# Embedding lookup, pairwise dot products and a three-layer MLP score

A Trainium2 kernel in raw Bass, and a series of changes to it. Each change is traced through the code, then its result is given.

The kernel scores 512 samples in four tiles of 128, following one Python list `STEPS` that PE, VectorE and ScalarE walk in the same order. Most embedding rows are gathered by indirect DMA into `rows` and turned by PE; ten 1000-row tables are instead found, five of them from a later column on, by one-hot matmuls, for which VectorE and ScalarE write 0/1 marks from spread ids. Both kinds of step pass through a ring of PSUM banks, and ScalarE copies each result into `rowsT`, counted by `taken`. PE then forms 27 × 27 products per sample in `gram_ps`, VectorE and ScalarE pick the pairs out of `gram`, and PE runs the three MLP layers through the two banks of `chain`. Counting semaphores order reuse between engines: `taken` for ring banks, `marks_used` for mark buffers, `turned` for gathered rows.

## The inputs

The reference program's inputs, by name, type and shape:

~~~text
dense_ctx: float32 [512, 16]
ids: int32 [512, 27]
tbl_0: float32 [1250, 128]
tbl_1: float32 [1000, 128]
tbl_2: float32 [1000, 128]
tbl_3: float32 [1250, 128]
tbl_4: float32 [12500, 128]
tbl_5: float32 [12500, 128]
tbl_6: float32 [1250, 128]
tbl_7: float32 [125000, 128]
tbl_8: float32 [1000, 128]
tbl_9: float32 [12500, 128]
tbl_10: float32 [1250, 128]
tbl_11: float32 [1250, 128]
tbl_12: float32 [1000, 128]
tbl_13: float32 [1250, 128]
tbl_14: float32 [12500, 128]
tbl_15: float32 [1000, 128]
tbl_16: float32 [12500, 128]
tbl_17: float32 [1000, 128]
tbl_18: float32 [1000, 128]
tbl_19: float32 [1250, 128]
tbl_20: float32 [1250, 128]
tbl_21: float32 [12500, 128]
tbl_22: float32 [1000, 128]
tbl_23: float32 [1000, 128]
tbl_24: float32 [1250, 128]
tbl_25: float32 [1000, 128]
tbl_26: float32 [12500, 128]
W_top1: float32 [367, 512]
b_top1: float32 [512]
W_top2: float32 [512, 256]
b_top2: float32 [256]
W_top3: float32 [256, 1]
~~~

## The kernel

This version passes the check below.

~~~python
from contextlib import ExitStack
import concourse.bass as bass
from concourse import mybir
F32 = mybir.dt.float32
F32R = mybir.dt.float32r
I32 = mybir.dt.int32
ALU = mybir.AluOpType
ACT = mybir.ActivationFunctionType
B, F, D = 512, 27, 128
DENSE, H1, H2 = 16, 512, 256
P = 128
STRIP = 32
BANK = 512
M1, M2 = H1 // P, H2 // P
TILES = [(b, P) for b in range(0, B, P)]
ROWS, ROWS_EACH = 1000, 8
TP = ROWS // ROWS_EACH
TP_EVEN = TP // 16 * 16
FOUND = [(1, 0), (2, 0), (8, 0), (12, 0), (15, 0), (17, 128), (18, 128), (22, 128), (23, 128), (25, 256)]
JOBS = [(s0, B - s0) for _, s0 in FOUND]
NEEDED = [len([1 for s0, _ in JOBS if s0 <= b0]) for b0, _ in TILES]
MARK_SIZE = 1024
def chunks(n):
    return 1 << (MARK_SIZE // n).bit_length() - 1
UNITS = [(j, c, c + chunks(n)) for j, (_, n) in enumerate(JOBS) for c in range(0, ROWS_EACH, chunks(n))]
BY_ACT = [u for u in UNITS if u[0] < NEEDED[0] and u[2] == ROWS_EACH]
BY_DVE = [u for u in UNITS if u not in BY_ACT]
MARK_BUFS, RAW_BUFS, SPLIT_BUFS, ROW_BUFS = 5, 3, 3, 2
def units_of(j):
    return [u for u in UNITS if u[0] == j]
def through(units, j):
    return len([u for u in units if u[0] <= j])
PLACES = [f for f in range(F) if f not in [x for x, _ in FOUND]] + [f for f, _ in FOUND[::-1]]
def place_of(j):
    return F - 1 - j
N_GATHERED = [F - n for n in NEEDED]
SLOTS = max(N_GATHERED)
AT_ID = [sum(N_GATHERED[:i]) for i in range(len(TILES))]
PER_BANK = BANK // P
GROUPS = [[range(g, min(g + PER_BANK, ng)) for g in range(0, ng, PER_BANK)] for ng in N_GATHERED]
TURN_BANKS = 2
K_STEPS = (F - 1) // 2
PAIRS = F * K_STEPS
BLOCKS = -(-(PAIRS + DENSE) // P)
PAIRS_IN = [min(P, PAIRS - c * P) for c in range(BLOCKS)]
K_IN = [min(P, PAIRS + DENSE - c * P) for c in range(BLOCKS)]
DENSE_AT = PAIRS_IN[-1]
PART_BLOCKS = [[0], list(range(1, BLOCKS))]
EARLY = P // K_STEPS + 1
WARM = 10
def steps():
    turns = [[("turn", i, g) for g in range(len(GROUPS[i]))] for i in range(len(TILES))]
    order = []
    first = NEEDED[0]
    for j in range(first):
        order += [("find", j), turns[0].pop(0)]
    order += turns[0]
    for i in range(len(TILES)):
        t = turns[i + 1] if i + 1 < len(TILES) else []
        lo, hi = NEEDED[i], NEEDED[min(i + 1, len(TILES) - 1)]
        cut = [lo + (hi - lo) * x // 3 for x in range(4)]
        f = [[("find", j) for j in range(cut[x], cut[x + 1])] for x in range(3)]
        l2 = [("l2", i - 1)] if 0 < i < len(TILES) - 1 else []
        l3 = [("l3", i - 1)] if i else []
        if i + 1 < len(TILES):
            order += [("gram", i, 0)] + t[:1] + [("gram", i, 1)] + l2 + f[0] + l3
        else:
            order += [("gram", i, 0)] + l3 + [("gram", i, 1)]
        if i + 1 == len(TILES):
            order += [("warm", WARM)]
        order += [("pairs", i, 0)] + t[1:2] + [("pairs", i, 1)] + t[2:3] + f[1]
        if i + 2 < len(TILES):
            order += t[3:4] + f[2] + t[4:] + [("l1", i)]
        else:
            order += [("l1", i)] + t[3:4] + [("l2", i)] + t[4:]
    order += [("l3", i)]
    return order
STEPS = steps()
RING = [s for s in STEPS if s[0] in ("find", "turn")]
TURNS = [s for s in STEPS if s[0] == "turn"]
def marks_order():
    made, used, before = 0, 0, []
    for s in STEPS:
        n = min(len(UNITS), used + MARK_BUFS)
        before.append(UNITS[made:n])
        made = max(made, n)
        if s[0] == "find":
            used += len(units_of(s[1]))
    return before
def build(nc, ids, found_ids, tables, w1, w2, small, denseT, out):
    ctx = ExitStack()
    with ctx:
        def sb(name, shape, dt=F32):
            return ctx.enter_context(nc.sbuf_tensor(name, shape, dt))
        def pb(name, shape):
            return ctx.enter_context(nc.psum_tensor(name, shape, F32))
        def sem(name):
            return ctx.enter_context(nc.semaphore(name))
        ids_sb = sb("ids_sb", [P, sum(N_GATHERED)], I32)
        rows = sb("rows", [P, ROW_BUFS, SLOTS, D])
        rowsT = sb("rowsT", [P, B * F])
        rowsT_f = rowsT[:, :].rearrange("p (b f) -> p f b", f=F)
        raw = sb("raw", [TP, RAW_BUFS, ROWS_EACH * D])
        high = sb("high", [TP, SPLIT_BUFS, ROWS_EACH * D], F32R)
        low = sb("low", [TP, SPLIT_BUFS, ROWS_EACH * D], F32R)
        fids = sb("fids", [len(FOUND), B], I32)
        fids_r = sb("fids_r", [len(FOUND), B], F32R)
        pick = sb("pick", [len(FOUND), len(FOUND), P], F32R)
        row_no_i = sb("row_no_i", [P, ROWS_EACH], I32)
        row_no = sb("row_no", [P, ROWS_EACH])
        away = sb("away", [TP, MARK_SIZE])
        marks = sb("marks", [TP, MARK_BUFS, MARK_SIZE], F32R)
        gram = sb("gram", [P, F + K_STEPS, STRIP])
        pairs = sb("pairs", [P, F, K_STEPS])
        pairs_flat = pairs[:, :, :].rearrange("p a k -> p (a k)")
        zT = sb("zT", [P, BLOCKS, B])
        w1_sb = sb("w1_sb", [P, BLOCKS, H1])
        w2_sb = sb("w2_sb", [P, M1, H2])
        small_sb = sb("small_sb", [P, M1 + M2 + M2])
        b1_sb, b2_sb, w3_sb = small_sb[:, 0:M1], small_sb[:, M1:M1 + M2], small_sb[:, M1 + M2:]
        h1T = sb("h1T", [P, M1, P])
        h2T = sb("h2T", [P, M2, P])
        y_sb = sb("y_sb", [1, B])
        ident = sb("ident", [P, P])
        turn_ps = pb("turn_ps", [P, TURN_BANKS, BANK])
        ids_ps = pb("ids_ps", [P, 2, BANK])
        gram_ps = pb("gram_ps", [P, STRIP, STRIP])
        chain = pb("chain", [P, 2, BANK])
        ids_in = sem("ids_in")
        fids_in = sem("fids_in")
        raw_in = [sem(f"raw_in{r}") for r in range(RAW_BUFS)]
        w1_in = sem("w1_in")
        w2_in = sem("w2_in")
        small_in = sem("small_in")
        dense_in = sem("dense_in")
        ident_zero = sem("ident_zero")
        ident_ready = sem("ident_ready")
        row_no_made = sem("row_no_made")
        row_no_ready = sem("row_no_ready")
        pad_ready = sem("pad_ready")
        pick_ready = sem("pick_ready")
        fids_ready = sem("fids_ready")
        row_in = [[sem(f"row_in{r}_{s}") for s in range(SLOTS)] for r in range(ROW_BUFS)]
        high_ready = sem("high_ready")
        low_ready = sem("low_ready")
        spread = sem("spread")
        marked = sem("marked")
        marked_too = sem("marked_too")
        away_ready = sem("away_ready")
        marks_used = sem("marks_used")
        turned = sem("turned")
        taken = sem("taken")
        products = sem("products")
        regrouped = sem("regrouped")
        repeated = sem("repeated")
        early_ready = sem("early_ready")
        late_ready = sem("late_ready")
        paired = sem("paired")
        z_ready = sem("z_ready")
        l1_done = sem("l1_done")
        h1_ready = sem("h1_ready")
        l2_done = sem("l2_done")
        h2_ready = sem("h2_ready")
        l3_done = sem("l3_done")
        y_ready = sem("y_ready")
        out_done = sem("out_done")
        def mark_of(unit, c):
            n = JOBS[unit[0]][1]
            return marks[:, UNITS.index(unit) % MARK_BUFS, (c - unit[1]) * n:(c - unit[1] + 1) * n]
        def marks_of(unit):
            j, c0, c1 = unit
            return marks[:, UNITS.index(unit) % MARK_BUFS, 0:(c1 - c0) * JOBS[j][1]].rearrange(
                "p (c b) -> p c b", c=c1 - c0)
        def window(n, a0, a1):
            flat = gram[0:n, :, :].rearrange("p j i -> p (j i)")
            start = flat[:, (a0 + 1) * STRIP + a0:]
            return bass.AP(start.tensor, start.offset,
                           [list(start.ap[0]), [STRIP + 1, a1 - a0], [STRIP, K_STEPS]])
        block = ctx.enter_context(nc.Block())
        @block.sync
        def _(sp):
            sp.dma_start(ids_sb[:, :], ids).then_inc(ids_in, 16)
            sp.dma_start(fids[:, :], found_ids).then_inc(fids_in, 16)
            for k, (f, _) in enumerate(FOUND):
                if k >= RAW_BUFS:
                    sp.wait_ge(low_ready, k - RAW_BUFS + 1)
                whole = tables[f].rearrange("(p r) d -> p (r d)", r=ROWS_EACH)
                for p0, p1 in ((0, TP_EVEN), (TP_EVEN, TP)):
                    sp.dma_start(raw[p0:p1, k % RAW_BUFS, :], whole[p0:p1, :]).then_inc(raw_in[k % RAW_BUFS], 16)
                if k == 1:
                    sp.dma_start(small_sb[:, :], small).then_inc(small_in, 16)
            sp.dma_start(zT[DENSE_AT:DENSE_AT + DENSE, BLOCKS - 1, :], denseT).then_inc(dense_in, 16)
            for c in range(BLOCKS):
                sp.dma_start(w1_sb[0:K_IN[c], c, :], w1[c * P:c * P + K_IN[c], :]).then_inc(w1_in, 16)
            sp.dma_start(w2_sb[:, :, :], w2.rearrange("(m p) n -> p m n", p=P)).then_inc(w2_in, 16)
            sp.wait_ge(y_ready, len(TILES))
            sp.dma_start(out, y_sb[:, :]).then_inc(out_done, 16)
            sp.wait_ge(out_done, 16)
        @block.gpsimd
        def _(pool):
            nc.gpsimd.memset(ident[:, :], 0.0).then_inc(ident_zero, 1)
            pool.wait_ge(ident_zero, 1)
            nc.gpsimd.affine_select(out=ident[:, :], in_=ident[:, :], compare_op=ALU.not_equal, fill=1.0,
                                    base=0, pattern=[[-1, P]], channel_multiplier=1).then_inc(ident_ready, 1)
            nc.gpsimd.iota(row_no_i[:, :], pattern=[[1, ROWS_EACH]], base=0,
                           channel_multiplier=ROWS_EACH).then_inc(row_no_made, 1)
            for i, (_, n) in enumerate(TILES):
                if i == 0:
                    pool.wait_ge(ids_in, 16)
                for s in range(N_GATHERED[i]):
                    if i >= ROW_BUFS and s % PER_BANK == 0:
                        pool.wait_ge(turned, TURNS.index(("turn", i - ROW_BUFS, s // PER_BANK)) + 1)
                    nc.gpsimd.indirect_dma_start(
                        out=rows[0:n, i % ROW_BUFS, s, :], out_offset=None, in_=tables[PLACES[s]],
                        in_offset=bass.IndirectOffsetOnAxis(ap=ids_sb[0:n, AT_ID[i] + s:AT_ID[i] + s + 1], axis=0),
                    ).then_inc(row_in[i % ROW_BUFS][s], 16)
        @block.tensor
        def _(pe):
            def use_ring(step):
                e = RING.index(step)
                if e >= TURN_BANKS:
                    pe.wait_ge(taken, e - TURN_BANKS + 1)
                return turn_ps[:, e % TURN_BANKS, :]
            def spread_ids(j):
                b0, n = JOBS[j]
                if j < NEEDED[0]:
                    if j >= 2:
                        pe.wait_ge(away_ready, j - 1)
                    nc.tensor.matmul(chain[:, j % 2, 0:n], pick[:, j, :], fids_r[:, b0:b0 + n],
                                     start=True, stop=True)
                if j >= 2:
                    pe.wait_ge(marked, through(BY_DVE, j - 2))
                nc.tensor.matmul(ids_ps[:, j % 2, 0:n], pick[:, j, :], fids_r[:, b0:b0 + n],
                                 start=True, stop=True).then_inc(spread, 1)
            pe.wait_ge(fids_ready, 1)
            pe.wait_ge(pick_ready, 1)
            spread_ids(0)
            spread_ids(1)
            pe.wait_ge(ident_ready, 1)
            pe.wait_ge(pad_ready, 1)
            in_ring = 0
            for step in STEPS:
                kind, i = step[:2]
                in_ring += kind in ("find", "turn")
                if kind == "find":
                    _, n = JOBS[i]
                    bank = use_ring(step)
                    pe.wait_ge(low_ready, i + 1)
                    for unit in units_of(i):
                        _, c0, c1 = unit
                        if c1 == ROWS_EACH and i + 2 < len(JOBS):
                            spread_ids(i + 2)
                        if unit in BY_ACT:
                            pe.wait_ge(marked_too, BY_ACT.index(unit) + 1)
                        else:
                            pe.wait_ge(marked, BY_DVE.index(unit) + 1)
                        for c in range(c0, c1):
                            for part in (high, low):
                                last = nc.tensor.matmul(
                                    bank[:, 0:n], part[:, i % SPLIT_BUFS, c * D:(c + 1) * D], mark_of(unit, c),
                                    start=c == 0 and part is high, stop=c == ROWS_EACH - 1 and part is low)
                        last.then_inc(marks_used, 1)
                elif kind == "turn":
                    n = TILES[i][1]
                    bank = use_ring(step)
                    for m, s in enumerate(GROUPS[i][step[2]]):
                        pe.wait_ge(row_in[i % ROW_BUFS][s], 16 * (i // ROW_BUFS + 1))
                        last = nc.tensor.transpose(bank[:, m * n:(m + 1) * n],
                                                   rows[0:n, i % ROW_BUFS, s, :], ident[0:n, 0:n])
                    last.then_inc(turned, 1)
                elif kind == "gram":
                    b0, n = TILES[i]
                    half = step[2]
                    if half == 0:
                        pe.wait_ge(taken, in_ring)
                        if i >= 1:
                            pe.wait_ge(regrouped, i)
                    for g in range(half * STRIP // 2, (half + 1) * STRIP // 2):
                        for s in range(n // STRIP):
                            at = (b0 + s * STRIP + g) * F
                            places = rowsT[:, at:at + F]
                            last = nc.tensor.matmul(gram_ps[s * STRIP:s * STRIP + F, g, 0:F], places, places,
                                                    start=True, stop=True)
                    if half == 1:
                        last.then_inc(products, 1)
                elif kind == "pairs":
                    n = TILES[i][1]
                    if step[2] == 0:
                        pe.wait_ge(early_ready, i + 1)
                        if i >= 1:
                            pe.wait_ge(y_ready, i)
                    else:
                        pe.wait_ge(late_ready, i + 1)
                    for c in PART_BLOCKS[step[2]]:
                        last = nc.tensor.transpose(chain[0:PAIRS_IN[c], step[2], c * P:c * P + n],
                                                   pairs_flat[0:n, c * P:c * P + PAIRS_IN[c]],
                                                   ident[0:n, 0:n])
                    last.then_inc(paired, 1)
                elif kind == "l1":
                    b0, n = TILES[i]
                    if i == 0:
                        pe.wait_ge(w1_in, 16 * BLOCKS)
                        pe.wait_ge(dense_in, 16)
                    for m in range(M1):
                        if m >= 2:
                            pe.wait_ge(h1_ready, M1 * i + m - 1)
                        for c in range(BLOCKS):
                            if m == 0 and c < 2:
                                pe.wait_ge(z_ready, 2 * i + c + 1)
                            last = nc.tensor.matmul(chain[:, m % 2, m * P:m * P + n],
                                                    w1_sb[0:K_IN[c], c, m * P:(m + 1) * P],
                                                    zT[0:K_IN[c], c, b0:b0 + n],
                                                    start=c == 0, stop=c == BLOCKS - 1)
                        last.then_inc(l1_done, 1)
                elif kind == "l2":
                    n = TILES[i][1]
                    if i == 0:
                        pe.wait_ge(w2_in, 16)
                    pe.wait_ge(h1_ready, M1 * i + M1 - 1)
                    for m in range(M2):
                        for c in range(M1):
                            if m == 0 and c == M1 - 1:
                                pe.wait_ge(h1_ready, M1 * i + M1)
                            last = nc.tensor.matmul(chain[:, m % 2, m * P:m * P + n],
                                                    w2_sb[:, c, m * P:(m + 1) * P], h1T[:, c, 0:n],
                                                    start=c == 0, stop=c == M1 - 1)
                        last.then_inc(l2_done, 1)
                elif kind == "warm":
                    for _ in range(i):
                        nc.tensor.matmul(ids_ps[:, 0, 0:256], high[:, 0, 0:P], marks[:, 0, 0:256], start=True, stop=True)
                elif kind == "l3":
                    n = TILES[i][1]
                    for c in range(M2):
                        pe.wait_ge(h2_ready, M2 * i + c + 1)
                        last = nc.tensor.matmul(chain[0:1, 0, 0:n], w3_sb[:, c:c + 1], h2T[:, c, 0:n],
                                                start=c == 0, stop=c == M2 - 1)
                    last.then_inc(l3_done, 1)
        @block.vector
        def _(dve):
            nc.vector.memset(gram_ps[:, :, :], 0.0).then_inc(pad_ready, 1)
            dve.wait_ge(ident_ready, 1)
            nc.vector.tensor_copy(pick[:, :, :], ident[0:len(FOUND), 0:len(FOUND)].rearrange("p (k o) -> p k o", o=1)
                                  .to_broadcast([len(FOUND), len(FOUND), P])).then_inc(pick_ready, 1)
            dve.wait_ge(row_no_made, 1)
            nc.vector.tensor_copy(row_no[:, :], row_no_i[:, :]).then_inc(row_no_ready, 1)
            dve.wait_ge(fids_in, 16)
            nc.vector.tensor_copy(fids_r[:, :], fids[:, :]).then_inc(fids_ready, 1)
            dve.wait_ge(row_no_ready, 1)
            def mark(unit):
                j, c0, c1 = unit
                n = JOBS[j][1]
                u = UNITS.index(unit)
                if c0 == 0:
                    dve.wait_ge(spread, j + 1)
                if u >= MARK_BUFS:
                    dve.wait_ge(marks_used, u - MARK_BUFS + 1)
                which = row_no[0:TP, c0:c1].rearrange("p (c o) -> p c o", o=1)
                index = ids_ps[0:TP, j % 2, 0:n].rearrange("p (o b) -> p o b", o=1)
                nc.vector.tensor_tensor(marks_of(unit), index.to_broadcast([TP, c1 - c0, n]),
                                        which.to_broadcast([TP, c1 - c0, n]), ALU.is_equal).then_inc(marked, 1)
                if c0 == 0:
                    dve.wait_ge(high_ready, j + 1)
                    nc.vector.tensor_tensor(low[:, j % SPLIT_BUFS, :], raw[:, j % RAW_BUFS, :],
                                            high[:, j % SPLIT_BUFS, :].bitcast(F32),
                                            ALU.subtract).then_inc(low_ready, 1)
            for (kind, i, *more), units in zip(STEPS, marks_order()):
                for unit in units:
                    if unit in BY_DVE:
                        mark(unit)
                if kind == "gram" and more[0] == 1:
                    n = TILES[i][1]
                    dve.wait_ge(products, i + 1)
                    if i >= 1:
                        dve.wait_ge(late_ready, i)
                    nc.vector.transpose(gram[0:n, 0:F, :], gram_ps[0:n, :, 0:F].rearrange("p s j -> p j s"),
                                        ).then_inc(regrouped, 1)
                    dve.wait_ge(regrouped, i + 1)
                    if i >= 1:
                        dve.wait_ge(paired, 2 * i)
                    nc.vector.tensor_copy(pairs[0:n, 0:EARLY, :], window(n, 0, EARLY)).then_inc(early_ready, 1)
                elif kind == "pairs":
                    b0, n = TILES[i]
                    dve.wait_ge(paired, 2 * i + more[0] + 1)
                    for c in PART_BLOCKS[more[0]]:
                        last = nc.vector.tensor_copy(zT[0:PAIRS_IN[c], c, b0:b0 + n],
                                                     chain[0:PAIRS_IN[c], more[0], c * P:c * P + n])
                    last.then_inc(z_ready, 1)
        @block.scalar
        def _(act):
            def split(k):
                act.wait_ge(raw_in[k % RAW_BUFS], 32 * (k // RAW_BUFS + 1))
                if k >= SPLIT_BUFS:
                    act.wait_ge(marks_used, through(UNITS, k - SPLIT_BUFS))
                nc.scalar.copy(high[:, k % SPLIT_BUFS, :], raw[:, k % RAW_BUFS, :]).then_inc(high_ready, 1)
            def mark(unit):
                j, c0, c1 = unit
                n = JOBS[j][1]
                u = UNITS.index(unit)
                if j == 0:
                    act.wait_ge(row_no_ready, 1)
                act.wait_ge(spread, j + 1)
                if j >= 1:
                    act.wait_ge(marked_too, j)
                for c in range(c0, c1):
                    last = nc.scalar.activation(away[:, (c - c0) * n:(c - c0 + 1) * n], chain[0:TP, j % 2, 0:n],
                                                ACT.Abs, bias=row_no[0:TP, c:c + 1], scale=-1.0)
                last.then_inc(away_ready, 1)
                act.wait_ge(away_ready, j + 1)
                if u >= MARK_BUFS:
                    act.wait_ge(marks_used, u - MARK_BUFS + 1)
                nc.scalar.activation(marks[:, u % MARK_BUFS, 0:(c1 - c0) * n], away[:, 0:(c1 - c0) * n], ACT.Relu,
                                     bias=1.0, scale=-1.0).then_inc(marked_too, 1)
            split(0)
            turns = 0
            for step, units in zip(STEPS, marks_order()):
                kind, i = step[:2]
                for unit in units:
                    if unit[1] == 0 and unit[0] + 1 < len(JOBS):
                        split(unit[0] + 1)
                    if unit in BY_ACT:
                        mark(unit)
                if kind == "find":
                    b0, n = JOBS[i]
                    act.wait_ge(marks_used, through(UNITS, i))
                    nc.scalar.copy(rowsT_f[:, place_of(i), b0:b0 + n],
                                   turn_ps[:, RING.index(step) % TURN_BANKS, 0:n]).then_inc(taken, 1)
                elif kind == "turn":
                    b0, n = TILES[i]
                    group = GROUPS[i][step[2]]
                    turns += 1
                    act.wait_ge(turned, turns)
                    src = turn_ps[:, RING.index(step) % TURN_BANKS, 0:len(group) * n]
                    nc.scalar.copy(rowsT_f[:, group[0]:group[-1] + 1, b0:b0 + n],
                                   src.rearrange("p (f b) -> p f b", b=n)).then_inc(taken, 1)
                elif kind == "gram" and step[2] == 1:
                    n = TILES[i][1]
                    act.wait_ge(regrouped, i + 1)
                    nc.scalar.copy(gram[0:n, F:F + K_STEPS, K_STEPS:F],
                                   gram[0:n, 0:K_STEPS, K_STEPS:F]).then_inc(repeated, 1)
                    act.wait_ge(repeated, i + 1)
                    nc.scalar.copy(pairs[0:n, EARLY:F, :], window(n, EARLY, F)).then_inc(late_ready, 1)
                elif kind == "l1":
                    n = TILES[i][1]
                    if i == 0:
                        act.wait_ge(small_in, 16)
                    for m in range(M1):
                        act.wait_ge(l1_done, M1 * i + m + 1)
                        nc.scalar.activation(h1T[:, m, 0:n], chain[:, m % 2, m * P:m * P + n], ACT.Relu,
                                             bias=b1_sb[:, m:m + 1]).then_inc(h1_ready, 1)
                elif kind == "l2":
                    n = TILES[i][1]
                    for m in range(M2):
                        act.wait_ge(l2_done, M2 * i + m + 1)
                        nc.scalar.activation(h2T[:, m, 0:n], chain[:, m % 2, m * P:m * P + n], ACT.Relu,
                                             bias=b2_sb[:, m:m + 1]).then_inc(h2_ready, 1)
                elif kind == "l3":
                    b0, n = TILES[i]
                    act.wait_ge(l3_done, i + 1)
                    nc.scalar.copy(y_sb[0:1, b0:b0 + n], chain[0:1, 0, 0:n]).then_inc(y_ready, 1)
def kernel(**inputs):
    import concourse.bacc as bacc
    import numpy as np
    from concourse.bass_utils import run_bass_kernel_spmd
    order = []
    for a in range(F):
        for k in range(1, K_STEPS + 1):
            low, high = sorted((PLACES[a], PLACES[(a + k) % F]))
            order.append(high * (high - 1) // 2 + low)
    order += range(PAIRS, PAIRS + DENSE)
    ids = np.asarray(inputs["ids"])
    w1 = np.asarray(inputs["W_top1"])
    b1, b2, w3 = (np.asarray(inputs[n]) for n in ("b_top1", "b_top2", "W_top3"))
    arrays = {
        "ids": np.concatenate([ids[b0:b0 + n, PLACES[:ng]] for (b0, n), ng in zip(TILES, N_GATHERED)], axis=1),
        "found_ids": np.ascontiguousarray(ids[:, [f for f, _ in FOUND]].T),
        **{f"tbl_{f}": np.asarray(inputs[f"tbl_{f}"]) for f in range(F)},
        "w1": np.ascontiguousarray(w1[order]),
        "w2": np.asarray(inputs["W_top2"]),
        "small": np.concatenate([x.reshape(-1, P).T for x in (b1, b2, w3)], axis=1),
        "denseT": np.ascontiguousarray(np.asarray(inputs["dense_ctx"]).T),
    }
    nc = bacc.Bacc("TRN2", target_bir_lowering=False, num_devices=1)
    at = {n: nc.dram_tensor(n, a.shape, mybir.dt.from_np(a.dtype), kind="ExternalInput").ap()
          for n, a in arrays.items()}
    out = nc.dram_tensor("y", (1, B), F32, kind="ExternalOutput").ap()
    build(nc, at["ids"], at["found_ids"], [at[f"tbl_{f}"] for f in range(F)],
          at["w1"], at["w2"], at["small"], at["denseT"], out)
    result = run_bass_kernel_spmd(nc, [arrays], core_ids=[0])
    return result.results[0]["y"].reshape(B, 1)
~~~

## The check

Each version is built for the chip and then run in the instruction-level simulator with its race detector on. The run must end, and the outputs must be finite and agree with the reference within bounds. A version can fail by a data race (a PSUM bank conflict among them), a semaphore race, a deadlock, NaN or inf, wrong values, a read of memory that it has not written, or a refusal by the build. The simulator fills memory that was never written with NaN and refuses most reads of bytes that still belong to an earlier tile.

## Change 1, to the kernel above

~~~diff
--- before.py
+++ after.py
@@ -63,12 +63,12 @@
         l2 = [("l2", i - 1)] if 0 < i < len(TILES) - 1 else []
         l3 = [("l3", i - 1)] if i else []
         if i + 1 < len(TILES):
-            order += [("gram", i, 0)] + t[:1] + [("gram", i, 1)] + l2 + f[0] + l3
+            order += [("gram", i, 0)] + t[:1] + [("gram", i, 1)] + l2 + f[0] + t[1:2] + l3
         else:
             order += [("gram", i, 0)] + l3 + [("gram", i, 1)]
         if i + 1 == len(TILES):
             order += [("warm", WARM)]
-        order += [("pairs", i, 0)] + t[1:2] + [("pairs", i, 1)] + t[2:3] + f[1]
+        order += [("pairs", i, 0)] + t[2:3] + [("pairs", i, 1)] + f[1]
         if i + 2 < len(TILES):
             order += t[3:4] + f[2] + t[4:] + [("l1", i)]
         else:
~~~

The change moves the turn of group t[1] from between the two pairs halves to just before l3, and places t[2] between those halves. Two things are to be checked: whether every turn of a tile still appears in STEPS exactly once and before that tile's gram, and whether the waits on taken, turned, y_ready and early_ready can all be met in the new order on every engine.

For i = 0, 1 and 2 the list `t` holds five turns, and the new lines use `t[:1]`, `t[1:2]`, `t[2:3]`, `t[3:4]` and `t[4:]` once each; at i = 2 the last two come from the `else` branch. `t[1:2]` still follows `f[0]` and `t[2:3]` still precedes `f[1]`, so `RING` and `TURNS` keep their order. All five turns of tile i + 1 stand before `("gram", i + 1, 0)`, whose `pe.wait_ge(taken, in_ring)` counts them.

Ring step e waits for `taken` e - 1, the copy of step e - 2, and ScalarE copies in `RING` order. ScalarE's wait on `turned` counts turns that PE issues in `TURNS` order. PE issues the turn and then `l3`; ScalarE copies the turn, then posts `y_ready` i for `l3`. `("pairs", i, 0)` follows both. VectorE posts `early_ready` i + 1 at `("gram", i, 1)`, after `products` i + 1 from PE's part of the same step and `paired` 2i from an earlier step. Each of these waits points to the same step or an earlier one in `STEPS`, on every engine.

Verdict: it passes the check.

Result: the version passed the check.

## Change 2, to the kernel above

~~~diff
--- before.py
+++ after.py
@@ -16,7 +16,7 @@
 ROWS, ROWS_EACH = 1000, 8
 TP = ROWS // ROWS_EACH
 TP_EVEN = TP // 16 * 16
-FOUND = [(1, 0), (2, 0), (8, 0), (12, 0), (15, 0), (17, 128), (18, 128), (22, 128), (23, 128), (25, 256)]
+FOUND = [(1, 0), (2, 0), (8, 0), (12, 0), (15, 0), (17, 128), (18, 128), (22, 128), (23, 256), (25, 256)]
 JOBS = [(s0, B - s0) for _, s0 in FOUND]
 NEEDED = [len([1 for s0, _ in JOBS if s0 <= b0]) for b0, _ in TILES]
 MARK_SIZE = 1024
~~~

The change makes the ninth FOUND field, table 23, be found for batch columns 256 onward only, so tile 1 gathers its rows instead. Two things are to be checked: whether place_of, PLACES and N_GATHERED still fill every place of rowsT once per tile, and whether the two jobs of 256 columns are marked in marks_order only after a spread_ids that PE can reach.

`FOUND` keeps its field order, so `PLACES` is unchanged: 17 gathered fields, then table 25 at place 17 and table 23 at place 18. `NEEDED` becomes [5, 8, 10, 10] and `N_GATHERED` [22, 19, 17, 17]. Tile 1 gathers places 0 to 18, and `place_of(j)` = 26 - j gives 26 down to 19 for jobs 0 to 7. Job 8 writes place 18 from column 256 on, where tiles 2 and 3 gather only 0 to 16. `cut` is [5, 6, 7, 8], then [8, 8, 9, 10], so finds 8 and 9 precede `("gram", 2, 0)`. Every place is filled once per tile.

Jobs 0 to 7 have four units each, job 8 has units 32 and 33, job 9 has 34 and 35. With five buffers, unit 32 is marked when `used` is 28, after find 6, which ran `spread_ids(8)`. Units 33 to 35 are marked when `used` is 32, after find 7, which ran `spread_ids(9)`. That call waits for `marked` 27, the 32 units of jobs 0 to 7 less ScalarE's five, and VectorE marks those before unit 32. Both spreads are reachable.

Verdict: it passes the check.

Result: the version passed the check.

## Change 3, to the kernel above

~~~diff
--- before.py
+++ after.py
@@ -23,9 +23,11 @@
 def chunks(n):
     return 1 << (MARK_SIZE // n).bit_length() - 1
 UNITS = [(j, c, c + chunks(n)) for j, (_, n) in enumerate(JOBS) for c in range(0, ROWS_EACH, chunks(n))]
-BY_ACT = [u for u in UNITS if u[0] < NEEDED[0] and u[2] == ROWS_EACH]
+HELPED = 4
+BY_ACT = [u for u in UNITS if u[0] < HELPED and u[2] == ROWS_EACH]
 BY_DVE = [u for u in UNITS if u not in BY_ACT]
-MARK_BUFS, RAW_BUFS, SPLIT_BUFS, ROW_BUFS = 5, 3, 3, 2
+MB = 8
+MARK_BUFS, RAW_BUFS, SPLIT_BUFS, ROW_BUFS = MB, 3, 3, 2
 def units_of(j):
     return [u for u in UNITS if u[0] == j]
 def through(units, j):
~~~

The change limits ScalarE's share of the marking to the first four jobs and raises MARK_BUFS from five to eight. Two things are to be checked: whether the write to chain that spread_ids still makes for every job below NEEDED[0] is harmless where HELPED excludes the job, and whether units marked up to eight ahead wait only on spread, high_ready and marks_used counts that can arrive.

`spread_ids(j)` writes `chain[:, j % 2, 0:n]` for j below `NEEDED[0]` = 5, while `BY_ACT` holds the last units of jobs 0 to 3. ScalarE's Abs groups therefore read banks 0, 1, 0, 1 and post `away_ready` four times. Job 4 writes bank 0 after `away_ready` 3, when job 2's read of it has ended. Bank 0 is next written by PE's own `("pairs", 0, 0)`, and the Trainium skill's page "PSUM — Partial Sum Buffer" states that PE's PSUM writes land in issue order. The extra write is harmless, and job 4's last unit is counted at `BY_DVE.index(unit) + 1` = 16.

With k finds done, `used` is 4k and marks reach unit 4k + 7, the end of job k + 1. Its `spread` count k + 2 comes from find k - 1, or before the loop. `marks_used` must reach 4k at most. `high_ready` k + 2 comes from `split(k + 1)`, run at job k's first unit. Job 9's units 36 and 37 enter when `used` is 32 and need `spread` 10 from find 7. All these counts arrive.

Verdict: it passes the check.

Result: the version passed the check.

## Change 4, on top of change 2

~~~diff
--- before.py
+++ after.py
@@ -16,7 +16,7 @@
 ROWS, ROWS_EACH = 1000, 8
 TP = ROWS // ROWS_EACH
 TP_EVEN = TP // 16 * 16
-FOUND = [(1, 0), (2, 0), (8, 0), (12, 0), (15, 0), (17, 128), (18, 128), (22, 128), (23, 256), (25, 256)]
+FOUND = [(1, 0), (2, 0), (8, 0), (12, 0), (15, 128), (17, 128), (18, 128), (22, 128), (23, 256), (25, 256)]
 JOBS = [(s0, B - s0) for _, s0 in FOUND]
 NEEDED = [len([1 for s0, _ in JOBS if s0 <= b0]) for b0, _ in TILES]
 MARK_SIZE = 1024
~~~

The change makes the field of table 15 be found from column 128 onward, so tile 0 gathers it and NEEDED[0] drops to four. Two things are to be checked: whether BY_ACT, spread_ids and the away_ready and marked waits agree on which jobs ScalarE marks, and whether the jobs redistributed over f[0], f[1] and f[2] are all found before the gram that reads them.

`NEEDED` becomes [4, 8, 10, 10]. `BY_ACT` takes jobs below `NEEDED[0]`, so it holds the last units of jobs 0 to 3, and `spread_ids` tests the same bound, so PE writes `chain` for those four. Jobs 2 and 3 wait for `away_ready` 1 and 2 out of four increments. `spread_ids(4)` writes only `ids_ps`, after `marked` 9: twelve units of jobs 0 to 2 less ScalarE's three, all marked by the step before find 2. Find 3 waits for `marked_too` 4, so ScalarE has left `chain` before `("pairs", 0, 0)` writes it. The four pieces agree.

For i = 0 `cut` is [4, 5, 6, 8]: find 4 is in `f[0]`, find 5 in `f[1]`, finds 6 and 7 in `f[2]`, all before `("gram", 1, 0)`. For i = 1 it is [8, 8, 9, 10], so finds 8 and 9 precede `("gram", 2, 0)`. The waits `pe.wait_ge(taken, in_ring)` ask for 10, 19 and 26 copies there. Tile 0 gathers places 0 to 22, and place 22 is table 15, so each gram finds its rows written.

Verdict: it passes the check.

Result: the version passed the check.

## Change 5, on top of change 3

~~~diff
--- before.py
+++ after.py
@@ -49,14 +49,17 @@
 DENSE_AT = PAIRS_IN[-1]
 PART_BLOCKS = [[0], list(range(1, BLOCKS))]
 EARLY = P // K_STEPS + 1
-WARM = 10
+WARM_ROWS = 6
+WARM = 5
+WARM_FIRST = 4
+WARM_SECOND = 5
 def steps():
     turns = [[("turn", i, g) for g in range(len(GROUPS[i]))] for i in range(len(TILES))]
     order = []
     first = NEEDED[0]
     for j in range(first):
         order += [("find", j), turns[0].pop(0)]
-    order += turns[0]
+    order += turns[0][:-1] + turns[0][-1:]
     for i in range(len(TILES)):
         t = turns[i + 1] if i + 1 < len(TILES) else []
         lo, hi = NEEDED[i], NEEDED[min(i + 1, len(TILES) - 1)]
@@ -65,12 +68,12 @@
         l2 = [("l2", i - 1)] if 0 < i < len(TILES) - 1 else []
         l3 = [("l3", i - 1)] if i else []
         if i + 1 < len(TILES):
-            order += [("gram", i, 0)] + t[:1] + [("gram", i, 1)] + l2 + f[0] + l3
+            order += [("gram", i, 0)] + t[:1] + [("gram", i, 1)] + l2 + f[0] + t[1:2] + l3
         else:
             order += [("gram", i, 0)] + l3 + [("gram", i, 1)]
         if i + 1 == len(TILES):
             order += [("warm", WARM)]
-        order += [("pairs", i, 0)] + t[1:2] + [("pairs", i, 1)] + t[2:3] + f[1]
+        order += [("pairs", i, 0)] + t[2:3] + [("pairs", i, 1)] + f[1]
         if i + 2 < len(TILES):
             order += t[3:4] + f[2] + t[4:] + [("l1", i)]
         else:
@@ -79,6 +82,8 @@
     return order
 STEPS = steps()
 RING = [s for s in STEPS if s[0] in ("find", "turn")]
+FIRST_RING = len([s for s in STEPS[:STEPS.index(("gram", 0, 0))] if s in RING])
+LAST_FIRST_TURN = ("turn", 0, len(GROUPS[0]) - 1)
 TURNS = [s for s in STEPS if s[0] == "turn"]
 def marks_order():
     made, used, before = 0, 0, []
@@ -139,7 +144,7 @@
         ident_ready = sem("ident_ready")
         row_no_made = sem("row_no_made")
         row_no_ready = sem("row_no_ready")
-        pad_ready = sem("pad_ready")
+        gram_cleared = sem("gram_cleared")
         pick_ready = sem("pick_ready")
         fids_ready = sem("fids_ready")
         row_in = [[sem(f"row_in{r}_{s}") for s in range(SLOTS)] for r in range(ROW_BUFS)]
@@ -166,6 +171,12 @@
         l3_done = sem("l3_done")
         y_ready = sem("y_ready")
         out_done = sem("out_done")
+        def ring_bank(step):
+            e = RING.index(step)
+            if e < FIRST_RING and e % (TURN_BANKS + 2) >= TURN_BANKS:
+                at = (e % (TURN_BANKS + 2) - TURN_BANKS) * STRIP // 2
+                return gram_ps[:, at:at + STRIP // 2, :].rearrange("p g j -> p (g j)")
+            return turn_ps[:, e % (TURN_BANKS + 2 if e < FIRST_RING else TURN_BANKS), :]
         def mark_of(unit, c):
             n = JOBS[unit[0]][1]
             return marks[:, UNITS.index(unit) % MARK_BUFS, (c - unit[1]) * n:(c - unit[1] + 1) * n]
@@ -220,12 +231,13 @@
         def _(pe):
             def use_ring(step):
                 e = RING.index(step)
-                if e >= TURN_BANKS:
-                    pe.wait_ge(taken, e - TURN_BANKS + 1)
-                return turn_ps[:, e % TURN_BANKS, :]
+                banks = TURN_BANKS + 2 if e < FIRST_RING else TURN_BANKS
+                if e >= banks:
+                    pe.wait_ge(taken, e - banks + 1)
+                return ring_bank(step)
             def spread_ids(j):
                 b0, n = JOBS[j]
-                if j < NEEDED[0]:
+                if j < HELPED:
                     if j >= 2:
                         pe.wait_ge(away_ready, j - 1)
                     nc.tensor.matmul(chain[:, j % 2, 0:n], pick[:, j, :], fids_r[:, b0:b0 + n],
@@ -234,12 +246,17 @@
                     pe.wait_ge(marked, through(BY_DVE, j - 2))
                 nc.tensor.matmul(ids_ps[:, j % 2, 0:n], pick[:, j, :], fids_r[:, b0:b0 + n],
                                  start=True, stop=True).then_inc(spread, 1)
+            def warm(times, bank):
+                for _ in range(times):
+                    nc.tensor.matmul(bank[:, 0:P], ident[:, :], ident[:, :], start=True, stop=True)
+            pe.wait_ge(ident_ready, 1)
+            warm(WARM_FIRST, turn_ps[:, 0, :])
             pe.wait_ge(fids_ready, 1)
             pe.wait_ge(pick_ready, 1)
             spread_ids(0)
             spread_ids(1)
-            pe.wait_ge(ident_ready, 1)
-            pe.wait_ge(pad_ready, 1)
+            warm(WARM_SECOND, turn_ps[:, 0, :])
+            pe.wait_ge(gram_cleared, 1)
             in_ring = 0
             for step in STEPS:
                 kind, i = step[:2]
@@ -265,6 +282,8 @@
                 elif kind == "turn":
                     n = TILES[i][1]
                     bank = use_ring(step)
+                    if step == LAST_FIRST_TURN:
+                        warm(WARM_ROWS, bank)
                     for m, s in enumerate(GROUPS[i][step[2]]):
                         pe.wait_ge(row_in[i % ROW_BUFS][s], 16 * (i // ROW_BUFS + 1))
                         last = nc.tensor.transpose(bank[:, m * n:(m + 1) * n],
@@ -328,8 +347,7 @@
                                                     start=c == 0, stop=c == M1 - 1)
                         last.then_inc(l2_done, 1)
                 elif kind == "warm":
-                    for _ in range(i):
-                        nc.tensor.matmul(ids_ps[:, 0, 0:256], high[:, 0, 0:P], marks[:, 0, 0:256], start=True, stop=True)
+                    warm(i, turn_ps[:, 0, :])
                 elif kind == "l3":
                     n = TILES[i][1]
                     for c in range(M2):
@@ -339,7 +357,7 @@
                     last.then_inc(l3_done, 1)
         @block.vector
         def _(dve):
-            nc.vector.memset(gram_ps[:, :, :], 0.0).then_inc(pad_ready, 1)
+            nc.vector.memset(gram_ps[:, :, :], 0.0).then_inc(gram_cleared, 1)
             dve.wait_ge(ident_ready, 1)
             nc.vector.tensor_copy(pick[:, :, :], ident[0:len(FOUND), 0:len(FOUND)].rearrange("p (k o) -> p k o", o=1)
                                   .to_broadcast([len(FOUND), len(FOUND), P])).then_inc(pick_ready, 1)
@@ -425,13 +443,13 @@
                     b0, n = JOBS[i]
                     act.wait_ge(marks_used, through(UNITS, i))
                     nc.scalar.copy(rowsT_f[:, place_of(i), b0:b0 + n],
-                                   turn_ps[:, RING.index(step) % TURN_BANKS, 0:n]).then_inc(taken, 1)
+                                   ring_bank(step)[:, 0:n]).then_inc(taken, 1)
                 elif kind == "turn":
                     b0, n = TILES[i]
                     group = GROUPS[i][step[2]]
                     turns += 1
                     act.wait_ge(turned, turns)
-                    src = turn_ps[:, RING.index(step) % TURN_BANKS, 0:len(group) * n]
+                    src = ring_bank(step)[:, 0:len(group) * n]
                     nc.scalar.copy(rowsT_f[:, group[0]:group[-1] + 1, b0:b0 + n],
                                    src.rearrange("p (f b) -> p f b", b=n)).then_inc(taken, 1)
                 elif kind == "gram" and step[2] == 1:
~~~

The change lets the first ring steps use gram_ps as two further banks through ring_bank, moves turns t[1] and t[2] earlier, ties spread_ids to HELPED and reworks the warm matmuls. Two things are to be checked: whether the taken waits protect each bank, gram_ps included, when the ring shrinks to two, and whether what the ring leaves in the padding of gram_ps never reaches pairs.

Five finds and six turns precede `("gram", 0, 0)`, so `FIRST_RING` is 11. For e = 0 to 10, `ring_bank` maps e % 4 to `turn_ps` bank 0, bank 1 and the two halves of `gram_ps`, each 16 × 32 = 512 floats, one bank. The wait for `taken` e - 3 covers step e - 4, the bank's last user. Step 11 takes `turn_ps` bank 1, last used by step 9, behind `taken` 10; step 12 takes bank 0, last used by step 8, behind `taken` 11. Ring writes to `gram_ps` follow `gram_cleared`, and `("gram", 0, 0)` waits for `taken` 11. Warm matmuls before the last first turn use that turn's own bank after its wait; those at tile 3 follow `taken` 31, every ring step; those before the loop are overwritten by find 0. Each bank is protected.

PE writes 27 of each 32 partitions, so the transpose carries ring data from partitions 27 to 31 into `gram[:, :, 27:32]`. `window` reads row a + 1 + k at column a, with a at most 26, and the repeat copy moves columns 13 to 26. Columns 27 to 31 stay out of `pairs`.

Verdict: it passes the check.

Result: the version passed the check.

## Change 6, on top of change 3

~~~diff
--- before.py
+++ after.py
@@ -16,14 +16,14 @@
 ROWS, ROWS_EACH = 1000, 8
 TP = ROWS // ROWS_EACH
 TP_EVEN = TP // 16 * 16
-FOUND = [(1, 0), (2, 0), (8, 0), (12, 0), (15, 0), (17, 128), (18, 128), (22, 128), (23, 128), (25, 256)]
+FOUND = [(1, 0), (2, 0), (8, 0), (12, 0), (15, 128), (17, 128), (18, 128), (22, 128), (23, 256), (25, 256)]
 JOBS = [(s0, B - s0) for _, s0 in FOUND]
 NEEDED = [len([1 for s0, _ in JOBS if s0 <= b0]) for b0, _ in TILES]
 MARK_SIZE = 1024
 def chunks(n):
     return 1 << (MARK_SIZE // n).bit_length() - 1
 UNITS = [(j, c, c + chunks(n)) for j, (_, n) in enumerate(JOBS) for c in range(0, ROWS_EACH, chunks(n))]
-HELPED = 4
+HELPED = 3
 BY_ACT = [u for u in UNITS if u[0] < HELPED and u[2] == ROWS_EACH]
 BY_DVE = [u for u in UNITS if u not in BY_ACT]
 MB = 8
@@ -49,7 +49,10 @@
 DENSE_AT = PAIRS_IN[-1]
 PART_BLOCKS = [[0], list(range(1, BLOCKS))]
 EARLY = P // K_STEPS + 1
-WARM = 10
+WARM_ROWS = 6
+WARM = 5
+WARM_FIRST = 4
+WARM_SECOND = 5
 def steps():
     turns = [[("turn", i, g) for g in range(len(GROUPS[i]))] for i in range(len(TILES))]
     order = []
@@ -70,7 +73,7 @@
             order += [("gram", i, 0)] + l3 + [("gram", i, 1)]
         if i + 1 == len(TILES):
             order += [("warm", WARM)]
-        order += [("pairs", i, 0)] + t[1:2] + [("pairs", i, 1)] + t[2:3] + f[1]
+        order += [("pairs", i, 0)] + t[2:3] + [("pairs", i, 1)] + f[1]
         if i + 2 < len(TILES):
             order += t[3:4] + f[2] + t[4:] + [("l1", i)]
         else:
@@ -79,6 +82,8 @@
     return order
 STEPS = steps()
 RING = [s for s in STEPS if s[0] in ("find", "turn")]
+FIRST_RING = len([s for s in STEPS[:STEPS.index(("gram", 0, 0))] if s in RING])
+LAST_FIRST_TURN = ("turn", 0, len(GROUPS[0]) - 1)
 TURNS = [s for s in STEPS if s[0] == "turn"]
 def marks_order():
     made, used, before = 0, 0, []
~~~

The change has tables 15 and 23 found from later columns, sets HELPED to three, adds warm and ring constants, and puts t[2:3] where t[1:2] stood between the pairs halves. Two things are to be checked: whether every group in GROUPS still has its turn in STEPS and TURNS, and whether units marked eight ahead for the two 256-column jobs wait on a spread that PE can reach.

For i = 0, 1 and 2, `order` takes `t[:1]` between the gram halves, `t[2:3]` between the pairs halves, then `t[3:4]` and `t[4:]`. The line with `l2 + f[0] + l3` is the one of the version it starts from and carries no `t[1:2]`. `GROUPS[1]`, `GROUPS[2]` and `GROUPS[3]` have five groups each, and index 1 is in none of the slices. `TURNS` therefore lacks `("turn", 1, 1)`, while tile 0's six turns are all listed.

With eight buffers, units 32 to 35 are marked just before find 7. Job 9 needs `spread` 10, posted in find 7's last unit, and PE gets there on `marked` 29, from units marked earlier. This place holds.

The gpsimd loop asks for `TURNS.index(("turn", i - ROW_BUFS, s // PER_BANK))`. At i = 2 it looks up tile 0's groups 0 to 4 and finds them. At i = 3, s = 4 it looks up `("turn", 1, 1)`, and `index` raises. Places 4 to 7 of `rowsT` would also stay unwritten from column 128 on, but the lookup happens while the stream is written, before anything runs, so the kernel is not built.

Verdict: the build refuses it.

Result: the version was refused by the build.

~~~text
ValueError: ('turn', 1, 1) is not in list
  line 493, in kernel: build(nc, at["ids"], at["found_ids"], [at[f"tbl_{f}"] for f in range(F)],
  line 206, in build: @block.gpsimd
  line 219, in _: pool.wait_ge(turned, TURNS.index(("turn", i - ROW_BUFS, s // PER_BANK)) + 1)
~~~

## Change 7, on top of change 5

~~~diff
--- before.py
+++ after.py
@@ -16,14 +16,14 @@
 ROWS, ROWS_EACH = 1000, 8
 TP = ROWS // ROWS_EACH
 TP_EVEN = TP // 16 * 16
-FOUND = [(1, 0), (2, 0), (8, 0), (12, 0), (15, 0), (17, 128), (18, 128), (22, 128), (23, 128), (25, 256)]
+FOUND = [(1, 0), (2, 0), (8, 0), (12, 0), (15, 128), (17, 128), (18, 128), (22, 128), (23, 256), (25, 256)]
 JOBS = [(s0, B - s0) for _, s0 in FOUND]
 NEEDED = [len([1 for s0, _ in JOBS if s0 <= b0]) for b0, _ in TILES]
 MARK_SIZE = 1024
 def chunks(n):
     return 1 << (MARK_SIZE // n).bit_length() - 1
 UNITS = [(j, c, c + chunks(n)) for j, (_, n) in enumerate(JOBS) for c in range(0, ROWS_EACH, chunks(n))]
-HELPED = 4
+HELPED = 3
 BY_ACT = [u for u in UNITS if u[0] < HELPED and u[2] == ROWS_EACH]
 BY_DVE = [u for u in UNITS if u not in BY_ACT]
 MB = 8
@@ -83,7 +83,6 @@
 STEPS = steps()
 RING = [s for s in STEPS if s[0] in ("find", "turn")]
 FIRST_RING = len([s for s in STEPS[:STEPS.index(("gram", 0, 0))] if s in RING])
-LAST_FIRST_TURN = ("turn", 0, len(GROUPS[0]) - 1)
 TURNS = [s for s in STEPS if s[0] == "turn"]
 def marks_order():
     made, used, before = 0, 0, []
@@ -246,16 +245,16 @@
                     pe.wait_ge(marked, through(BY_DVE, j - 2))
                 nc.tensor.matmul(ids_ps[:, j % 2, 0:n], pick[:, j, :], fids_r[:, b0:b0 + n],
                                  start=True, stop=True).then_inc(spread, 1)
-            def warm(times, bank):
+            def warm(times):
                 for _ in range(times):
-                    nc.tensor.matmul(bank[:, 0:P], ident[:, :], ident[:, :], start=True, stop=True)
+                    nc.tensor.matmul(turn_ps[:, 0, 0:P], ident[:, :], ident[:, :], start=True, stop=True)
             pe.wait_ge(ident_ready, 1)
-            warm(WARM_FIRST, turn_ps[:, 0, :])
+            warm(WARM_FIRST)
             pe.wait_ge(fids_ready, 1)
             pe.wait_ge(pick_ready, 1)
             spread_ids(0)
             spread_ids(1)
-            warm(WARM_SECOND, turn_ps[:, 0, :])
+            warm(WARM_SECOND)
             pe.wait_ge(gram_cleared, 1)
             in_ring = 0
             for step in STEPS:
@@ -282,8 +281,6 @@
                 elif kind == "turn":
                     n = TILES[i][1]
                     bank = use_ring(step)
-                    if step == LAST_FIRST_TURN:
-                        warm(WARM_ROWS, bank)
                     for m, s in enumerate(GROUPS[i][step[2]]):
                         pe.wait_ge(row_in[i % ROW_BUFS][s], 16 * (i // ROW_BUFS + 1))
                         last = nc.tensor.transpose(bank[:, m * n:(m + 1) * n],
@@ -347,7 +344,7 @@
                                                     start=c == 0, stop=c == M1 - 1)
                         last.then_inc(l2_done, 1)
                 elif kind == "warm":
-                    warm(i, turn_ps[:, 0, :])
+                    warm(i)
                 elif kind == "l3":
                     n = TILES[i][1]
                     for c in range(M2):
~~~

The change has tables 15 and 23 found from later columns, sets HELPED to three, removes the warm matmuls before tile 0's last turn and fixes warm's target as turn_ps bank 0. Two things are to be checked: whether the last job's marks, made before find 7, wait on a spread that PE can reach, and whether turn_ps bank 0 holds no unread data at each call of warm.

`NEEDED` is [4, 8, 10, 10]; jobs 0 to 7 have four units, jobs 8 and 9 two, 36 in all. After find 6 `used` is 28, and 28 + 8 = 36, so VectorE marks units 32 to 35 before find 7. Unit 34 opens job 9 and waits for `spread` 10, posted by `spread_ids(9)` in find 7's last unit. For that PE needs `low_ready` 8 and `marked` 29, the 32 units less ScalarE's three, both from units marked by the step after find 5. It also needs `taken` 16, the copies through `("turn", 1, 3)`. VectorE's `high_ready` 10 comes from `split(9)`, which needs `marks_used` 28, reached in find 6. PE reaches the spread while VectorE waits.

`warm(WARM_FIRST)` and `warm(WARM_SECOND)` run before the loop, and find 0 overwrites `turn_ps` bank 0 ahead of ScalarE's first copy. The step `("warm", WARM)` follows `("gram", 3, 0)`, which waited for `taken` 31, the ten finds and 21 turns. Only `l3` and the second gram half stand between, so bank 0 holds nothing unread.

Verdict: it passes the check.

Result: the version passed the check.
